# A change to a kernel

A Trainium2 kernel in raw Bass for eight cores. Each change is traced through the code before it is run; then its result is given, and at the end why.

## The inputs

From the reference program:

~~~python
kernel_name = 'mk_sandwich_d1_jaxref_4096_87aedc'
def setup_inputs(seed: int = 0):
    np.random.seed(seed)
    _w = jnp.asarray
    def _L0_attn_setup():
        import jax, jax.numpy as jnp
        import numpy as np
        BLOCK_H = 32
        BLOCK_W = 32
        N_FEAT = 4096
        K_FEAT = 4096
        key = jax.random.key(seed)
        k1, k2, k3 = jax.random.split(key, 3)
        data = jax.random.normal(k1, (4, 1024, K_FEAT), dtype=jnp.float32)
        weight = jax.random.normal(k2, (N_FEAT, K_FEAT), dtype=jnp.float32) * 0.02
        nb, kb = (N_FEAT // BLOCK_H, K_FEAT // BLOCK_W)
        block_pattern = jax.random.randint(k3, (nb, kb), 0, 2, dtype=jnp.int32)
        mask = jnp.repeat(jnp.repeat(block_pattern, BLOCK_H, axis=0), BLOCK_W, axis=1)
        return {'data': data, 'weight': weight, 'mask': mask}
    _L0_attn_in = _L0_attn_setup()
    def _L0_ffn_setup():
        import jax, jax.numpy as jnp
        import numpy as np
        N_EXPERTS = 28
        TOP_K = 2
        RANK = 8
        LORA_ALPHA = 16
        SCALING = LORA_ALPHA / RANK
        TEMP = 1.0
        key = jax.random.key(seed)
        ks = jax.random.split(key, 5)
        B, S, D_IN, D_OUT = (4, 2048, 4096, 4096)
        x = jax.random.normal(ks[0], (B, S, D_IN), dtype=jnp.float32)
        base_W = jax.random.normal(ks[1], (D_OUT, D_IN), dtype=jnp.float32) * (1.0 / np.sqrt(D_IN))
        gate_W = jax.random.normal(ks[2], (N_EXPERTS, D_IN), dtype=jnp.float32) * (1.0 / np.sqrt(D_IN))
        lora_A = jax.random.normal(ks[3], (N_EXPERTS, RANK, D_IN), dtype=jnp.float32) * (1.0 / np.sqrt(D_IN))
        lora_B = jax.random.normal(ks[4], (N_EXPERTS, D_OUT, RANK), dtype=jnp.float32) * 0.01
        return {'x': x, 'base_W': base_W, 'gate_W': gate_W, 'lora_A': lora_A, 'lora_B': lora_B}
    _L0_ffn_in = _L0_ffn_setup()
    _d = {
        "L0_attn_data": _L0_attn_in["data"],
        "L0_attn_weight": _L0_attn_in["weight"],
        "L0_attn_mask": _L0_attn_in["mask"],
        "L0_ffn_base_W": _L0_ffn_in["base_W"],
        "L0_ffn_gate_W": _L0_ffn_in["gate_W"],
        "L0_ffn_lora_A": _L0_ffn_in["lora_A"],
        "L0_ffn_lora_B": _L0_ffn_in["lora_B"],
    }
    _x0 = _d["L0_attn_data"]
    _d["L0_attn_data"] = jax.random.normal(jax.random.fold_in(jax.random.key(seed), 1), (1, 16384, 4096), dtype=_x0.dtype)
    del _x0
    return _d
~~~

## The kernel

This version passes the check below. Parts that the changes do not touch are left out, as marked.

~~~python
import numpy as np
import ml_dtypes
import concourse.bass as bass
import concourse.mybir as mybir
from concourse.bass_utils import run_bass_kernel_spmd
F32 = mybir.dt.float32
BF16 = mybir.dt.bfloat16
I32 = mybir.dt.int32
AF = mybir.ActivationFunctionType
ALU = mybir.AluOpType
AX = mybir.AxisListType
NEG_BIG = -1e30
EPS = 1e-5
RSQRT_SEED = 1597463007.0
D = 4096
T = 2048
NT = 16
KC = 32
SW = 512
NW = 256
# ... lines 21 to 23 left out
AGW = ER + NE
SCALING = 2.0
SLOT = 16 * SW
G0 = list(range(0, 8))
# ... lines 28 to 33 stand in the diff
        self.nw = nw
        self.col = col
        self.pieces = pieces
        self.tiles = tiles
# ... lines 38 to 49 stand in the diff
    for w, tiles in [(w, G0) for w in range(7)] + [(7, ALL)] + [
# ... lines 51 to 61 left out
JA, AG_ITEM, JB = jobs()
LAST_ITEM = JB[-2].pieces[1][0]
# ... lines 64 to 76 stand in the diff
            ages = {w: max(i for i in range(item) if slot_of[i] == w) for w in range(3)}
# ... lines 78 to 80 left out
    for item, where in enumerate(slot_of):
        same = [i for i in range(item) if slot_of[i] == where]
        out.append((where, same[-1] if same else None, len(same)))
# ... lines 84 to 116 stand in the diff
                yield "th", None, [t]
# ... lines 118 to 121 left out
    for job in JB[:8]:
        for sub in job.subs[:2]:
# ... lines 124 to 131 left out
    for sub in JB[7].subs[2:]:
        yield "tg", None, sub
        yield "b", JB[7], sub
    for job in JB[8:-2]:
        for sub in job.subs:
            yield "b", job, sub
    for job in JB[-2:]:
# ... lines 139 to 141 left out
        for job in JB[-2:]:
            yield "b", job, [t]
def narrow(job):
    return job.nw == NW
def direct(job):
    return job in JB[-2:]
class Count:
    def __init__(self):
        self.unit_free = []
# ... lines 151 to 155 left out
        self.rows_done = {}
# ... lines 157 to 163 stand in the diff
                self.rows_done[kind, tiles[0]] = ev
# ... lines 165 to 174 left out
            else:
                for t in tiles:
                    ev += 1
# ... lines 178 to 185 stand in the diff
                    self.mm_of[kind, job.n0, t] = m
                if tiles[-1] == job.tiles[-1]:
                    if len(job.pieces) == 2:
                        first += 1
                        self.item_free[job.pieces[0][0]] = ("ra", first)
# ... lines 191 to 201 stand in the diff
    ag = agf.reshape(KC, 128, AGW).transpose(1, 0, 2)
    lbf = np.zeros((256, D), dtype=f)
    lbf[:ER] = loraB.transpose(0, 2, 1).reshape(ER, D)
# ... lines 205 to 212 stand in the diff
                lb=c(lb, dtype=f).reshape(8, 128, 2 * SW),
                id=idm)
def build(nc, io):
    x_ap, xp_ap, y_ap = io["x"], io["xp"], io["y"]
    wtn, wtw, mk, bw = io["wtn"], io["wtw"], io["mk"], io["bw"]
    ag, lb, id_ap = io["ag"], io["lb"], io["id"]
    stg = {"a": nc.dram_tensor("stga", [NT, 128, D], BF16).ap(),
           "b": nc.dram_tensor("stgb", [NT, 128, D], BF16).ap()}
# ... lines 221 to 223 left out
    sb = lambda name, shape, dt: st_.enter_context(nc.sbuf_tensor(name, shape, dt))
    sem = lambda name: st_.enter_context(nc.semaphore(name))
# ... lines 226 to 234 stand in the diff
    bm = sb("bm", [128, 128], F32)
    msum = sb("msum", [128, 128], F32)
    bst = sb("bst", [128, 48], F32)
    sst = sb("sst", [128, 600], F32)
    ps = [st_.enter_context(nc.psum_tensor(f"ps{i}", [128, 512], F32))
# ... lines 240 to 247 stand in the diff
                    ("k2", 4 * NE)):
        off[name] = cur
        cur += n
    assert cur <= 600
    gx = sb("gx", [128, 64], F32)
    goff = {"d": 0, "e": 4, "o": 8, "p1": 12, "p2": 16, "t": 20, "c1": 24,
            "c2": 28, "t3": 32}
    def S(name, i=0, n=1):
        return sst[:, off[name] + i:off[name] + i + n]
    def G(name, i=0, n=1):
        return gx[:, goff[name] + i:goff[name] + i + n]
    def slot(t):
        return xT[:, t * D:(t + 1) * D]
    def lhsT(t, k):
        return xT[:, t * D + k * 128:t * D + (k + 1) * 128]
    def slot3(t):
        return slot(t).rearrange("p (k z) -> p k z", k=KC, z=128)
    def wslot(item, n=SLOT):
        where = PLACE[item][0]
        if where == LAST_SLOT:
            return xT[:, 6 * D:8 * D]
# ... lines 269 to 287 stand in the diff
        b = n % NXR
        return misc[:, b * 2048:(b + 1) * 2048].bitcast(F32)
# ... lines 290 to 295 stand in the diff
    def lbt(j):
# ... lines 297 to 309 left out
    OUT = out_buffers()
    def fo(n):
# ... lines 312 to 321 stand in the diff
    s_x1w = pair("s_x1w"); c_tg = sem("c_tg")
    s_z = [sem(f"s_z{i}") for i in range(3)]
    s_fx = [sem(f"s_fx{i}") for i in range(3)]
    s_out = [sem(f"s_out{i}") for i in range(4)]
# ... lines 326 to 336 stand in the diff
            eng.wait_ge(free_sem[what], n)
# ... lines 338 to 342 left out
    NPIECE = 64
    with nc.Block() as block:
        @block.gpsimd
# ... lines 346 to 356 stand in the diff
                    g.wait_ge(c_mm, CNT.mm_of["b", JB[7].n0, G0[-1]])
                elif before is not None:
                    what, n = CNT.item_free[before]
                    g.wait_ge(free_sem[what], n)
# ... lines 361 to 371 stand in the diff
                    g.wait_ge(c_mm, CNT.jobs_out["b", before.n0,
                                                 before.tiles[-1]])
                else:
                    g.wait_ge(c_mr, NPIECE)
                g.dma_start(lbt(j), lb[JB[j].n0 // SW]).then_inc(s_lb[j % 2], 16)
            def b_piece(j, h):
                item = JB[j].pieces[h][0]
                weights(item, wslot(item), bw[JB[j].n0 // SW][h])
            def b_job(j):
# ... lines 381 to 416 stand in the diff
                a_piece(JA[j], 1)
# ... lines 418 to 431 left out
            b_piece(n - 1, 1)
# ... lines 433 to 449 stand in the diff
            def load_xr(t, c):
                n = t * 4 + c
# ... lines 452 to 457 stand in the diff
                                         c * 1024:(c + 1) * 1024]
# ... lines 459 to 502 left out
        def _(pe):
# ... lines 504 to 506 left out
            def bank(n):
                return ps[n % BANKS]
            def piece_ready(kind, item):
# ... lines 510 to 512 left out
                if kind == "a":
                    pe.wait_ge(c_wm, item + 1)
                else:
                    where, _, uses = PLACE[item]
                    pe.wait_ge(s_w[where], 16 * (uses + 1))
            def token_ready(kind, t):
# ... lines 519 to 525 stand in the diff
                for i, t in enumerate(tiles):
                    z8 = (t % 8) * 256
                    for c in range(2):
                        z = (c * 4 + i) * 128
                        ins = pe.transpose(
                            bank(n)[:].bitcast(BF16)[:, z:z + 128],
# ... lines 532 to 565 stand in the diff
                elif kind == "h":
# ... lines 567 to 577 left out
                else:
# ... lines 579 to 581 left out
                    for h, (item, k0, k1) in enumerate(job.pieces):
# ... lines 583 to 588 left out
                        for i, t in enumerate(tiles):
# ... lines 590 to 599 left out
                            if last and low:
                                wait_use(pe, s_lb, j)
                                if ("g", t) not in seen:
                                    seen.add(("g", t))
                                    pe.wait_ge(c_ev, CNT.rows_done["tg", t])
# ... lines 605 to 610 left out
                            if last:
                                ins.then_inc(c_mm, 1)
# ... lines 613 to 633 stand in the diff
                sc.wait_ge(c_ev, CNT.sub_done["b", t])
                for q in range(2):
                    n = 2 * t + q
                    b, uses = OUT[n]
                    if uses:
                        sc.wait_ge(s_out[b], 16 * uses)
# ... lines 640 to 648 stand in the diff
                if kind == "tg":
                    tg += 1
                    sc.wait_ge(c_tg, tg)
                    z = (tiles[0] % 8) * 128
                    sc.activation(
# ... lines 654 to 656 left out
                            "p (k z) -> p k z", k=2, z=512),
# ... lines 658 to 667 stand in the diff
                        sc.activation(slot(t)[:, q * 1024:(q + 1) * 1024],
                                      ps[u % BANKS][:].bitcast(BF16), AF.Copy
# ... lines 670 to 678 stand in the diff
                        sc.wait_ge(c_d, t // 4 + 1)
                        sc.activation(G("e", 0, 4), G("d", 0, 4), AF.Exp
                                      ).then_inc(c_e, 1)
                    u += 1
# ... lines 683 to 689 stand in the diff
                        if direct(job):
# ... lines 691 to 699 stand in the diff
                        sc.activation(p, p, AF.Square,
                                      accum_out=qcol[:, col:col + 1]
                                      ).then_inc(c_ev, 1)
                        ev += 1
                        u += 1
                        if direct(job):
# ... lines 706 to 708 left out
                                final(t - 1)
# ... lines 710 to 729 stand in the diff
            def vf(ins):
                ins.then_inc(c_v, 1)
                nv["n"] += 1
            def vw():
                v.wait_ge(c_v, nv["n"])
            def rsqrt(out, n):
                vw()
                vf(v.tensor_scalar(S("hv", 0, n), S("v1", 0, n), -0.5, None,
                                   ALU.mult))
                vf(v.tensor_scalar(out.bitcast(I32), S("v1", 0, n).bitcast(I32),
                                   -0.5, RSQRT_SEED, ALU.mult, ALU.add))
                for _ in range(3):
                    vw()
                    vf(v.tensor_tensor(S("t4", 0, n), out, out, ALU.mult))
                    vw()
                    vf(v.tensor_tensor(S("t4", 0, n), S("t4", 0, n),
                                       S("hv", 0, n), ALU.mult))
                    vw()
                    vf(v.scalar_tensor_tensor(out, S("t4", 0, n), 1.5, out,
# ... lines 749 to 758 stand in the diff
                                    AX.X, ALU.add).then_inc(c_mr, 1)
                v.wait_ge(c_mr, q0 + n)
                vf(v.tensor_scalar(bm[:, 2 * q0:2 * (q0 + n)],
                                   msum[:, 2 * q0:2 * (q0 + n)], 0.0, None,
                                   ALU.is_gt))
            def masked(job, h):
                item, k0, k1 = job.pieces[h]
                w3 = wslot(item).rearrange("p (k n) -> p k n", k=k1 - k0,
                                           n=job.nw)
# ... lines 768 to 775 stand in the diff
                        c = job.n0 // 32 + b
                        ins = v.tensor_scalar(w3[:, p0:p1, b * 32:(b + 1) * 32],
# ... lines 778 to 793 stand in the diff
                def cols(a):
                    return a[:, t0 * NCA:(t0 + n) * NCA].rearrange(
                        "p (t c) -> p t c", t=n, c=NCA)[:, :, 0:nc_]
                vf(v.tensor_reduce(S("asum", 0, n), cols(acol), AX.X, ALU.add))
                vf(v.tensor_reduce(S("qsum", 0, n), cols(qcol), AX.X, ALU.add))
                vw()
                vf(v.tensor_scalar(S("mu", 0, n), S("asum", 0, n), 1.0 / D,
                                   None, ALU.mult))
                vw()
                vf(v.tensor_tensor(S("t4", 0, n), S("mu", 0, n),
                                   S("mu", 0, n), ALU.mult))
                vw()
                vf(v.scalar_tensor_tensor(S("v1", 0, n), S("qsum", 0, n),
                                          1.0 / D, S("t4", 0, n), ALU.mult,
# ... lines 808 to 816 stand in the diff
                                              S("t4", 0, n), ALU.max, ALU.add))
                else:
                    vf(v.tensor_scalar(S("v1", 0, n), S("v1", 0, n), 0.0, EPS,
                                       ALU.max, ALU.add))
                rsqrt(S(rname, t0, n), n)
                vw()
                vf(v.scalar_tensor_tensor(S(mname, t0, n), S("mu", 0, n), -1.0,
                                          S(rname, t0, n), ALU.mult, ALU.mult))
# ... lines 825 to 847 left out
                vf(v.tensor_scalar(S("v1"), S("mv", 2 * (t % 2) + 1), EPS, None,
                                   ALU.add))
                rsqrt(S("r1", t % 2), 1)
                vw()
            def rows(t):
                wait_use(v, s_x1w, t)
# ... lines 854 to 868 stand in the diff
                    lg = S("lg", i * NE, NE)
                    v.wait_ge(c_hs, t + 1)
# ... lines 871 to 950 left out
            def last(t):
                v.wait_ge(s_fx[t % 3], 16 * (t // 3 + 1))
                for q in range(2):
                    n = 2 * t + q
                    v.wait_ge(c_fa, n - 15)
                    v.tensor_tensor(fo(n), fo(n),
                                    fx(t)[:, 2048 * q:2048 * (q + 1)],
# ... lines 958 to 1012 stand in the diff
# ... lines 1013 to 1029 left out
def kernel(L0_attn_data, L0_attn_weight, L0_attn_mask, L0_ffn_base_W,
           L0_ffn_gate_W, L0_ffn_lora_A, L0_ffn_lora_B):
    n_cores = 8
# ... lines 1033 to 1039 stand in the diff
        np.asarray(L0_ffn_base_W, dtype=np.float32),
        np.asarray(L0_ffn_gate_W, dtype=np.float32),
        np.asarray(L0_ffn_lora_A, dtype=np.float32),
        np.asarray(L0_ffn_lora_B, dtype=np.float32))
# ... lines 1044 to 1046 left out
    io["x"] = nc.dram_tensor("x", [T, D], F32, kind="ExternalInput").ap()
    io["xp"] = nc.dram_tensor("xp", [T, D], F32, kind="ExternalInput").ap()
    io["y"] = nc.dram_tensor("y", [T, D], F32, kind="ExternalOutput").ap()
    for nm, dt_ in (("wtn", F32), ("wtw", F32), ("mk", I32), ("bw", F32),
                    ("ag", F32), ("lb", F32), ("id", BF16)):
        io[nm] = nc.dram_tensor(nm, list(host[nm].shape), dt_,
# ... lines 1053 to 1063 left out
~~~

## The check

Each version is built for the chip and then run in the instruction-level simulator with its race detector on. The run must end, and the outputs must be finite and agree with the reference within bounds. A version can fail by a data race, a semaphore race, a deadlock, NaN or inf, wrong values, a read of memory that it has not written, or a refusal by the build. The simulator fills memory that was never written with NaN and refuses most reads of bytes that still belong to an earlier tile.

## Change 1, to the kernel above

~~~diff
--- before.py
+++ after.py
@@ -28,6 +28,7 @@
 G1 = list(range(8, 16))
 ALL = G0 + G1
 BANKS = 8
+NARROW = 4
 class Job:
     def __init__(self, n0, nw, col, pieces, tiles, sub=4):
         self.n0 = n0
@@ -38,12 +39,12 @@
         self.subs = [tiles[i:i + sub] for i in range(0, len(tiles), sub)]
 def jobs():
     a, b, n = [], [], 0
-    for j in range(2):
+    for j in range(NARROW):
         a.append(Job(j * NW, NW, j, [(n, 0, 32)], ALL))
         n += 1
-    for w, tiles in ((1, ALL), (2, ALL), (3, ALL), (4, G0), (5, G0), (6, G0),
+    for w, tiles in ((2, ALL), (3, ALL), (4, G0), (5, G0), (6, G0),
                      (7, ALL), (6, G1), (5, G1), (4, G1)):
-        a.append(Job(w * SW, SW, w + 1, [(n, 0, 16), (n + 1, 16, 32)], tiles))
+        a.append(Job(w * SW, SW, w + 2, [(n, 0, 16), (n + 1, 16, 32)], tiles))
         n += 2
     ag = [n]
     n += 1
@@ -64,13 +65,11 @@
 MISC_SLOT = 3
 LAST_SLOT = 4
 def places():
-    last_misc = JA[7].pieces[1][0]
+    last_misc = JA[8].pieces[1][0]
     slot_of = []
     for item in range(LAST_ITEM):
-        if item < 2:
-            slot_of.append(item)
-        elif item < last_misc:
-            slot_of.append([MISC_SLOT, 2, 0, 1][(item - 2) % 4])
+        if item < last_misc:
+            slot_of.append([0, 1, 2, MISC_SLOT][item % 4])
         elif item == last_misc:
             slot_of.append(MISC_SLOT)
         else:
@@ -84,33 +83,32 @@
     return out, last_misc
 PLACE, LAST_MISC = places()
 PACE = {2: (7, 11), 3: (7, 15), 4: (6, 11), 5: (6, 15), 6: (5, 11), 7: (5, 15)}
-NCA = 9
+NCA = 10
 NCB = 8
-WARM_TO = 5
-WARM = 16
-SHARED = 7
-AHEAD = 8
-BACKLOG = {7: [0, 1, 2, 3], 9: [4, 5, 6, 7], 11: [8, 9], 13: [10, 11],
-           15: [12, 13, 14, 15]}
+FIRST = """s0 0.0 s1 s2 1.0 s3 2.0 3.0 0.1 1.1 2.1 s4 3.1 s5 4.0 s6 4.1 s7 5.0
+5.1 6.0 6.1 7.0 7.1 0.2 1.2 2.2 s8 3.2 4.2 s9 5.2 s10 6.2 7.2 s11 8.0 8.1 s12
+9.0 9.1 s13 10.0 10.1 s14 11.0 11.1 s15 12.0 8.2 13.0 9.2 14.0 10.2 15.0 12.1
+13.1 14.1 15.1 11.2 12.2 13.2 14.2 15.2""".split()
 BEHIND = ({2: [0], 3: [1], 4: [2], 5: [3, 4], 6: [5], 7: [6, 7]},
           {3: [8], 4: [9], 5: [10], 6: [11, 12], 7: [13], 8: [14], 9: [15]})
 def steps():
-    done = 1
-    yield "tp", None, [0]
-    for t in range(NT):
-        while done < NT and done <= t + (1 if t < 4 else 2):
-            yield "tp", None, [done]
-            done += 1
-        yield "a", JA[0], [t]
-        for e in BACKLOG.get(t, []):
-            yield "a", JA[1], [e]
-    for job in JA[2:8]:
-        for sub in job.subs:
+    for word in FIRST:
+        if word[0] == "s":
+            yield "sm", None, [int(word[1:])]
+        else:
+            t, c = word.split(".")
+            yield "a", JA[int(c)], [int(t)]
+    for sub in JA[3].subs:
+        yield "a", JA[3], sub
+    for job in JA[4:9]:
+        for i, sub in enumerate(job.subs):
             yield "a", job, sub
-    for sub in JA[8].subs[:2]:
-        yield "a", JA[8], sub
+            if job in JA[4:6] and i % 2:
+                yield "vs", None, [4 * (2 * JA.index(job) - 8 + i // 2)]
+    for sub in JA[9].subs[:2]:
+        yield "a", JA[9], sub
     n = 0
-    for job in JA[8:]:
+    for job in JA[9:]:
         for sub in job.subs[-2:]:
             yield "a", job, sub
             for t in BEHIND[0].get(n, []):
@@ -157,7 +155,11 @@
         self.mm_of = {}
         ev = hu = m = first = st = 0
         for kind, job, tiles in steps():
-            if kind in ("tp", "th"):
+            if kind == "sm":
+                self.unit_free.append(("r0", tiles[0] + 1))
+            elif kind == "vs":
+                self.unit_free.append(("v0", tiles[0] // 4 + 1))
+            elif kind == "th":
                 for _ in range(4):
                     ev += 1
                     self.unit_free.append(("ev", ev))
@@ -178,8 +180,7 @@
                     m += 1
                     self.unit_free.append(("ev", ev))
                     self.out_of[kind, job.n0, t] = ev
-                    if not narrow(job) or m % 2:
-                        st += 1
+                    st += 1
                     if not direct(job):
                         self.store_of[kind, t] = st - 1
                     self.sub_done[kind, t] = ev
@@ -191,11 +192,22 @@
                     self.item_free[job.pieces[-1][0]] = ("mm", m)
                     self.jobs_out[kind, job.n0, tiles[-1]] = m
 CNT = Count()
+def units_of(what):
+    out, n = {}, 0
+    for kind, job, tiles in steps():
+        if kind == what:
+            out[tiles[0]] = n
+        n += (4 if kind == "th" else
+              1 if kind in ("tg", "sm", "vs") else len(tiles))
+    return out
+SUM_UNIT = units_of("sm")
+VAR_UNIT = units_of("vs")
 def host_layouts(W, mask, baseW, gateW, loraA, loraB):
     f = np.float32
     wp = W.reshape(8, SW, 128, 32).transpose(0, 2, 3, 1)
-    wtn = np.stack([wp[0][:, :, j * NW:(j + 1) * NW] for j in range(2)])
-    wtw = wp[1:].reshape(7, 128, 2, 16, SW).transpose(0, 2, 1, 3, 4)
+    wtn = np.stack([wp[j // 2][:, :, j % 2 * NW:(j % 2 + 1) * NW]
+                    for j in range(NARROW)])
+    wtw = wp[2:].reshape(6, 128, 2, 16, SW).transpose(0, 2, 1, 3, 4)
     mk = mask.reshape(8, 16, 32, 128, 32).transpose(0, 3, 1, 2, 4)
     bw = baseW.reshape(8, SW, 2, 16, 128).transpose(0, 2, 4, 3, 1)
     agf = np.concatenate([loraA.reshape(ER, D).T, gateW.T], axis=1)
@@ -205,8 +217,8 @@
     lb = lbf.reshape(2, 128, 8, SW).transpose(2, 1, 0, 3)
     idm = np.asarray(np.eye(128).astype(ml_dtypes.bfloat16))
     c = np.ascontiguousarray
-    return dict(wtn=c(wtn, dtype=f).reshape(2, 128, 32 * NW),
-                wtw=c(wtw, dtype=f).reshape(7, 2, 128, 16 * SW),
+    return dict(wtn=c(wtn, dtype=f).reshape(NARROW, 128, 32 * NW),
+                wtw=c(wtw, dtype=f).reshape(6, 2, 128, 16 * SW),
                 mk=c(mk, dtype=np.int32).reshape(8, 128, 16 * 1024),
                 bw=c(bw, dtype=f).reshape(8, 2, 128, 16 * SW),
                 ag=c(ag, dtype=f).reshape(128, KC * AGW),
@@ -226,9 +238,12 @@
     pair = lambda n: [sem(n + "0"), sem(n + "1")]
     xT = sb("xT", [128, NT * D], BF16)
     ring = sb("ring", [128, 3 * SLOT], BF16)
-    misc = sb("misc", [128, 12288], BF16)
+    misc = sb("misc", [128, 16384], BF16)
     evs = sb("evs", [128, 2 * 1024], BF16)
-    reg = sb("reg", [128, 4096], BF16)
+    reg = misc[:, 12288:16384]
+    ones = sb("ones", [128, 128], BF16)
+    sqp = sb("sqp", [128, 4 * 128], F32)
+    sqt = sb("sqt", [128, 128], F32)
     ident = sb("ident", [128, 128], BF16)
     acol = sb("acol", [128, NT * NCA], F32)
     qcol = sb("qcol", [128, NT * NCA], F32)
@@ -240,8 +255,8 @@
           for i in range(BANKS)]
     off = {}
     cur = 0
-    for name, n in (("mv", 4), ("v1", 4), ("hv", 4), ("t4", 4), ("mv0", 2 * NT),
-                    ("nm0", NT), ("asum", 4), ("qsum", 4), ("mu", 4),
+    for name, n in (("mv", 4), ("v1", 4), ("hv", 4), ("t4", 4), ("v0", NT),
+                    ("one", 1), ("asum", 4), ("qsum", 4), ("mu", 4),
                     ("rA", NT), ("mrA", NT), ("r1", 2), ("fr", 1), ("rB", NT),
                     ("mrB", NT), ("lg", 4 * NE), ("m8", 32), ("i1", 8),
                     ("i2", 8), ("z1", NE), ("z2", NE), ("k1", 4 * NE),
@@ -269,19 +284,16 @@
         if where == MISC_SLOT:
             return misc[:, 0:n]
         return ring[:, where * SLOT:where * SLOT + n]
-    XSET = [0, 1, 2] * 4 + [0, 1, 0, 1]
+    XSET = [0, 1, 2, 3, 0, 1, 2, 3, 0, 1, 2, 4, 0, 2, 4, 0]
     def xprev(t):
         same = [e for e in range(t) if XSET[e] == XSET[t]]
         return same[-1] if same else None
     def xuse(t):
         return sum(XSET[e] == XSET[t] for e in range(t))
-    LAST_IN_MISC = max(t for t in range(NT) if XSET[t] == 0)
-    LAST_IN_RING = max(t for t in range(NT) if XSET[t] == 1)
-    assert LAST_IN_MISC == 14 and LAST_IN_RING == 15
     def xf(t):
-        return (misc[:, 0:8192], ring[:, 2 * SLOT:3 * SLOT], xT[:, 12 * D:14 * D])[XSET[t]].bitcast(F32)
-    def xn(t):
-        return (misc[:, 8192:12288], slot(15), slot(14))[XSET[t]]
+        return (misc[:, 0:8192], xT[:, 12 * D:14 * D], xT[:, 14 * D:16 * D],
+                ring[:, 2 * SLOT:3 * SLOT], misc[:, 8192:16384])[XSET[t]].bitcast(F32)
+    sqb = misc[:, 8192:12288].bitcast(F32)
     NXR = 5
     hfb = misc[:, 10240:12288]
     def xr(n):
@@ -290,6 +302,8 @@
     def mpiece(q):
         if q < 8:
             return xT[:, 8 * D + q * 2048:8 * D + (q + 1) * 2048]
+        if q < 16:
+            return misc[:, 8192 + (q % 4) * 2048:8192 + (q % 4 + 1) * 2048]
         return reg[:, (q % 2) * 2048:(q % 2 + 1) * 2048]
     def hbt(g):
         return reg[:, 0:2048] if g == 0 else misc[:, 0:2048]
@@ -312,10 +326,11 @@
         b = OUT[n][0]
         z = misc[:, 2048 + 4096 * b:2048 + 4096 * (b + 1)] if b < 2 else slot(n // 2)
         return z.bitcast(F32)
-    s_w = [sem(f"s_w{i}") for i in range(5)]; s_wa = sem("s_wa")
+    s_w = [sem(f"s_w{i}") for i in range(5)]
+    s_na = [sem(f"s_na{i}") for i in range(NARROW)]
     s_m = pair("s_m"); s_lb = pair("s_lb")
-    s_x = [sem(f"s_x{i}") for i in range(3)]
-    s_me = [sem(f"s_me{i}") for i in range(8)]
+    s_x = [sem(f"s_x{i}") for i in range(5)]
+    s_me = [sem(f"s_me{i}") for i in range(16)]
     s_st = [sem(f"s_st{i}") for i in range(4)]; s_id = sem("s_id")
     s_y = [sem(f"s_y{i}") for i in range(2)]
     s_xr = [sem(f"s_xr{i}") for i in range(NXR)]
@@ -326,11 +341,13 @@
     c_fr = sem("c_fr"); c_fa = sem("c_fa")
     c_tp = sem("c_tp"); c_mm = sem("c_mm"); c_hs = sem("c_hs")
     c_ra = sem("c_ra"); c_ev = sem("c_ev"); c_hu = sem("c_hu")
-    c_xn = sem("c_xn"); c_xq = sem("c_xq"); c_r0 = sem("c_r0"); c_mr = sem("c_mr")
+    c_xc = sem("c_xc"); c_sm = sem("c_sm"); c_r0 = sem("c_r0"); c_mr = sem("c_mr")
+    c_on = sem("c_on"); c_sq = sem("c_sq"); c_sr = sem("c_sr"); c_vs = sem("c_vs")
+    c_v0 = sem("c_v0")
     c_wm = sem("c_wm"); c_v = sem("c_v"); c_x1 = sem("c_x1")
     c_h = sem("c_h"); c_d = sem("c_d")
     c_e = sem("c_e"); c_y = sem("c_y")
-    free_sem = {"ev": c_ev, "hu": c_hu, "hs": c_hs, "ra": c_ra, "mm": c_mm}
+    free_sem = {"r0": c_r0, "v0": c_v0, "ev": c_ev, "hu": c_hu, "hs": c_hs, "ra": c_ra, "mm": c_mm}
     def wait_bank(eng, u):
         if u >= BANKS:
             what, n = CNT.unit_free[u - BANKS]
@@ -346,11 +363,32 @@
         def _(g):
             def mask_of(q0, n):
                 for q in range(q0, q0 + n):
-                    if q >= 10:
-                        g.wait_ge(c_mr, q - 1)
+                    if q == 12:
+                        g.wait_ge(c_r0, max(t for t in range(NT) if XSET[t] == 4) + 1)
+                    if q >= 16:
+                        g.wait_ge(c_mr, max(q - 1, 16))
                     g.dma_start(mpiece(q), mk[q // 8][:, (q % 8) * 2048:
                                                       (q % 8 + 1) * 2048]
-                                ).then_inc(s_me[q] if q < 8 else s_m[q % 2], 16)
+                                ).then_inc(s_me[q] if q < 16 else s_m[q % 2], 16)
+            def token_rows(t):
+                if xprev(t) is not None:
+                    g.wait_ge(c_r0, xprev(t) + 1)
+                elif XSET[t] == 4:
+                    g.wait_ge(c_mr, 12)
+                g.dma_start(xf(t), xp_ap[t * 128:(t + 1) * 128, :]
+                            ).then_inc(s_x[XSET[t]], 16)
+            def columns(c):
+                item = JA[c].pieces[0][0]
+                where, _, uses = PLACE[item]
+                w = wslot(item)
+                if c == 2:
+                    g.wait_ge(c_r0, max(t for t in range(NT) if XSET[t] == 3) + 1)
+                if c == 3:
+                    g.wait_ge(c_r0, max(t for t in range(NT) if XSET[t] == 0) + 1)
+                g.dma_start(w[:, 0:SLOT // 2], wtn[c][:, 0:SLOT // 2]
+                            ).then_inc(s_na[c], 16)
+                g.dma_start(w[:, SLOT // 2:SLOT], wtn[c][:, SLOT // 2:SLOT]
+                            ).then_inc(s_w[where], 16)
             def weights(item, dst, src):
                 where, before, _ = PLACE[item]
                 if item == LAST_ITEM:
@@ -361,11 +399,7 @@
                 g.dma_start(dst, src).then_inc(s_w[where], 16)
             def a_piece(job, h):
                 item = job.pieces[h][0]
-                if job.nw == NW:
-                    src = wtn[job.n0 // NW]
-                else:
-                    src = wtw[job.n0 // SW - 1][h]
-                weights(item, wslot(item), src)
+                weights(item, wslot(item), wtw[job.n0 // SW - 2][h])
             def low_rank(j):
                 if j >= 2:
                     before = JB[j - 2]
@@ -381,36 +415,28 @@
                 low_rank(j)
                 b_piece(j, 0)
                 b_piece(j, 1)
-            def normalised(t):
-                g.wait_ge(c_r0, t + 1)
-                g.wait_ge(c_tp, 4 * (xprev(t) + 1))
-                g.tensor_scalar(xn(t)[:, 2048:4096], xf(t)[:, 2048:4096],
-                                S("nm0", t), None, ALU.add).then_inc(c_xq, 1)
+            token_rows(0)
             mask_of(0, 4)
-            g.dma_start(ring[:, 0:SLOT // 2], wtn[0][:, 0:SLOT // 2]).then_inc(s_wa, 16)
-            g.dma_start(ring[:, SLOT // 2:SLOT], wtn[0][:, SLOT // 2:SLOT]
-                        ).then_inc(s_w[0], 16)
-            for t in range(NT):
-                if t == 3:
-                    mask_of(4, 4)
-                    a_piece(JA[1], 0)
-                if t >= SHARED:
-                    normalised(t)
-                if t == 4:
-                    mask_of(8, 2)
-                if t in (8, 10, 12):
-                    mask_of(t + 2, 2)
-                if t == LAST_IN_MISC:
-                    g.wait_ge(c_xn, LAST_IN_MISC + 1)
-                    g.wait_ge(c_xq, LAST_IN_MISC + 1 - SHARED)
-                    a_piece(JA[2], 0)
-            g.wait_ge(c_xn, LAST_IN_RING + 1)
-            g.wait_ge(c_xq, LAST_IN_RING + 1 - SHARED)
-            a_piece(JA[2], 1)
+            columns(0)
+            for t in range(1, 4):
+                token_rows(t)
+            mask_of(4, 4)
+            columns(1)
+            for t in range(4, 8):
+                token_rows(t)
+            mask_of(8, 4)
+            columns(2)
+            for t in range(8, NT):
+                token_rows(t)
+            mask_of(12, 4)
+            columns(3)
             mask_of(16, 8)
-            a_piece(JA[3], 0)
-            made = 24
-            for j in range(3, len(JA)):
+            a_piece(JA[4], 0)
+            a_piece(JA[4], 1)
+            mask_of(24, 8)
+            a_piece(JA[5], 0)
+            made = 32
+            for j in range(5, len(JA)):
                 if made < NPIECE:
                     mask_of(made, 8)
                     made += 8
@@ -433,17 +459,6 @@
         @block.sync
         def _(sy):
             sy.dma_start(ident[:], id_ap).then_inc(s_id, 16)
-            for t in range(NT):
-                if xprev(t) is not None:
-                    sy.wait_ge(c_xn, xprev(t) + 1)
-                    if xprev(t) >= SHARED:
-                        sy.wait_ge(c_xq, xprev(t) + 1 - SHARED)
-                if t == 1:
-                    sy.wait_ge(s_me[2], 16)
-                if t == 2:
-                    sy.wait_ge(s_w[0], 16)
-                sy.dma_start(xf(t), xp_ap[t * 128:(t + 1) * 128, :]
-                             ).then_inc(s_x[XSET[t]], 16)
             def load_y(t):
                 wait_store(sy, CNT.store_of["a", t])
                 sy.dma_start(slot(t), stg["a"][t]).then_inc(s_y[t % 2], 16)
@@ -452,6 +467,8 @@
                 if n == 0:
                     what, m = CNT.item_free[LAST_MISC]
                     sy.wait_ge(free_sem[what], m)
+                if n == 4:
+                    sy.wait_ge(c_sr, 2 * NT)
                 if n >= NXR:
                     sy.wait_ge(c_x1, n - NXR + 1)
                 sy.dma_start(xr(n), x_ap[t * 128:(t + 1) * 128,
@@ -519,7 +536,10 @@
                 if (kind, t) in seen:
                     return
                 seen.add((kind, t))
-                pe.wait_ge(c_ev, CNT.rows_done["tp" if kind == "a" else "th", t])
+                if kind == "a":
+                    pe.wait_ge(c_r0, t + 1)
+                else:
+                    pe.wait_ge(c_ev, CNT.rows_done["th", t])
             def turn_gated(n, tiles):
                 pe.wait_ge(c_hu, tiles[-1] + 1)
                 wait_bank(pe, n)
@@ -532,34 +552,42 @@
                             hfb[:, z8 + c * 128:z8 + (c + 1) * 128],
                             ident[:])
                 ins.then_inc(c_tg, 1)
-            def warm(n):
-                wait_bank(pe, n)
-                for k in range(WARM):
-                    pe.matmul(bank(n)[:], lhsT(0, k), slot(0)[:, 0:512],
-                              start=True, stop=True)
             gated = None
             for kind, job, tiles in steps():
                 if kind == "tg":
                     gated = (u, tiles)
                     u += 1
-                elif kind in ("tp", "th"):
+                elif kind == "sm":
                     t = tiles[0]
-                    if kind == "tp":
-                        if t == 0:
-                            pe.wait_ge(s_id, 16)
-                        pe.wait_ge(c_xn, t + 1)
-                        rows = xn(t)
-                    else:
-                        pe.wait_ge(c_h, t + 1)
-                        rows = slot(t)
+                    if t == 0:
+                        pe.wait_ge(c_on, 2)
+                    pe.wait_ge(c_xc, t + 1)
+                    wait_bank(pe, u)
+                    for k in range(KC):
+                        ins = pe.matmul(bank(u)[:, 0:128], ones[:], lhsT(t, k),
+                                        start=(k == 0), stop=(k == KC - 1))
+                    ins.then_inc(c_sm, 1)
+                    u += 1
+                elif kind == "vs":
+                    pe.wait_ge(c_sr, 2 * (tiles[0] + 4))
+                    wait_bank(pe, u)
+                    for i in range(4):
+                        ins = pe.matmul(bank(u)[:, i:i + 1],
+                                        sqp[:, i * 128:(i + 1) * 128], S("one"),
+                                        start=True, stop=True)
+                    ins.then_inc(c_vs, 1)
+                    u += 1
+                elif kind == "th":
+                    t = tiles[0]
+                    if t == 0:
+                        pe.wait_ge(s_id, 16)
+                    pe.wait_ge(c_h, t + 1)
                     for q in range(4):
                         wait_bank(pe, u)
-                        if kind == "tp" and q == 2 and t >= SHARED:
-                            pe.wait_ge(c_xq, t + 1 - SHARED)
                         for k in range(8):
                             ins = pe.transpose(
                                 bank(u)[:].bitcast(BF16)[:, k * 128:(k + 1) * 128],
-                                rows[:, (8 * q + k) * 128:(8 * q + k + 1) * 128],
+                                slot(t)[:, (8 * q + k) * 128:(8 * q + k + 1) * 128],
                                 ident[:])
                         ins.then_inc(c_tp, 1)
                         u += 1
@@ -613,21 +641,30 @@
                             elif tiles[-1] == job.tiles[-1] and t == tiles[-1]:
                                 ins.then_inc(c_ra, 1)
                     u += len(tiles)
-                    if job is JA[0] and tiles[0] <= WARM_TO:
-                        warm(u)
         @block.scalar
         def _(sc):
             u = 0
             tp = 0
             m = 0
             ev = 0
-            def normalised(t):
-                sc.wait_ge(c_r0, t + 1)
-                if xprev(t) is not None:
-                    sc.wait_ge(c_tp, 4 * (xprev(t) + 1))
-                n = 2048 if t >= SHARED else D
-                sc.activation(xn(t)[:, 0:n], xf(t)[:, 0:n], AF.Identity,
-                              bias=S("nm0", t)).then_inc(c_xn, 1)
+            def rounded(t):
+                sc.wait_ge(s_x[XSET[t]], 16 * (xuse(t) + 1))
+                if t == 8:
+                    sc.wait_ge(c_mr, 8)
+                if t == 12:
+                    sc.wait_ge(c_r0, max(e for e in range(NT) if XSET[e] == 1) + 1)
+                if t == 14:
+                    sc.wait_ge(c_r0, max(e for e in range(NT) if XSET[e] == 2) + 1)
+                sc.activation(slot(t), xf(t), AF.Copy).then_inc(c_xc, 1)
+            def squares(n):
+                t, h = n // 2, n % 2
+                sc.wait_ge(c_r0, NT)
+                if n == 0:
+                    sc.wait_ge(c_mr, 16)
+                else:
+                    sc.wait_ge(c_sr, n)
+                sc.activation(sqb, slot(t)[:, 2048 * h:2048 * (h + 1)], AF.Square
+                              ).then_inc(c_sq, 1)
             def final(t):
                 sc.wait_ge(c_fr, t - 7)
                 sc.wait_ge(s_z[t % 3], 16 * (t // 3 + 1))
@@ -640,9 +677,7 @@
                     sc.activation(fo(n), fz(t)[:, 2048 * q:2048 * (q + 1)],
                                   AF.Identity, bias=S("mrB", t),
                                   scale=S("rB", t)).then_inc(c_fa, 1)
-            def ahead(t):
-                return min(t + 1 if t < AHEAD else t + 2, NT - 1)
-            normalised(0)
+            rounded(0)
             tg = 0
             d = 0
             for kind, job, tiles in steps():
@@ -658,10 +693,14 @@
                         AF.Copy).then_inc(c_ev, 1)
                     ev += 1
                     u += 1
-                elif kind in ("tp", "th"):
+                elif kind == "sm":
+                    if tiles[0] + 1 < NT:
+                        rounded(tiles[0] + 1)
+                    u += 1
+                elif kind == "vs":
+                    u += 1
+                elif kind == "th":
                     t = tiles[0]
-                    if kind == "tp" and 8 <= t < 12:
-                        sc.wait_ge(c_mr, 2 * (t - 7))
                     for q in range(4):
                         tp += 1
                         sc.wait_ge(c_tp, tp)
@@ -670,9 +709,6 @@
                                       ).then_inc(c_ev, 1)
                         ev += 1
                         u += 1
-                    if kind == "tp":
-                        for e in range(ahead(t - 1) + 1, ahead(t) + 1):
-                            normalised(e)
                 elif kind == "h":
                     t = tiles[0]
                     if t % 4 == 3:
@@ -683,7 +719,6 @@
                 else:
                     for t in tiles:
                         col = t * NCA + job.col
-                        half = m % 2 if narrow(job) else 0
                         m += 1
                         sc.wait_ge(c_mm, m)
                         p = ps[u % BANKS][:, 0:job.nw]
@@ -691,9 +726,9 @@
                             sc.wait_ge(c_y, 2 * (t - 2))
                             out = fz(t)[:, job.n0:job.n0 + job.nw]
                         else:
-                            if half == 0 and d >= 4:
+                            if d >= 4:
                                 sc.wait_ge(s_st[d % 4], 16 * (d // 4))
-                            e0 = (d % 4) * SW + half * NW
+                            e0 = (d % 4) * SW
                             out = evs[:, e0:e0 + job.nw]
                         sc.activation(out, p, AF.Copy,
                                       accum_out=acol[:, col:col + 1])
@@ -710,20 +745,15 @@
                             if job is JB[-1] and t == G1[-1]:
                                 final(t)
                             continue
-                        if narrow(job) and half == 0:
-                            first = t
-                            continue
-                        if narrow(job):
-                            src = evs[:, e0 - NW:e0 + NW].rearrange(
-                                "p (a n) -> p a n", a=2, n=NW)
-                            dst = stg[kind][first:t + 1, :,
-                                            job.n0:job.n0 + NW].transpose([1, 0, 2])
-                        else:
-                            src = evs[:, e0:e0 + SW]
-                            dst = stg[kind][t][:, job.n0:job.n0 + SW]
+                        src = evs[:, e0:e0 + job.nw]
+                        dst = stg[kind][t][:, job.n0:job.n0 + job.nw]
                         sc.wait_ge(c_ev, ev)
                         sc.dma_start(dst, src).then_inc(s_st[d % 4], 16)
                         d += 1
+                        if job in JA[4:6] and (t // 4) % 2 == 0:
+                            e = 16 * (JA.index(job) - 4) + 8 * (t // 8) + 2 * (t % 4)
+                            squares(e)
+                            squares(e + 1)
         @block.vector
         def _(v):
             nv = {"n": 0}
@@ -749,10 +779,10 @@
                                               ALU.add, ALU.mult))
             def mask_of(q0, n):
                 for q in range(q0, q0 + n):
-                    if q < 8:
+                    if q < 16:
                         v.wait_ge(s_me[q], 16)
                     else:
-                        v.wait_ge(s_m[q % 2], 16 * (q // 2 - 3))
+                        v.wait_ge(s_m[q % 2], 16 * (q // 2 - 7))
                     v.tensor_reduce(msum[:, 2 * q:2 * q + 2],
                                     mpiece(q).rearrange("p (b z) -> p b z",
                                                         b=2, z=1024),
@@ -768,8 +798,8 @@
                 where, _, uses = PLACE[item]
                 vw()
                 parts = [(0, k1 - k0, s_w[where], 16 * (uses + 1))]
-                if item == 0:
-                    parts = [(0, 16, s_wa, 16), (16, 32, s_w[0], 16)]
+                if narrow(job):
+                    parts = [(0, 16, s_na[item], 16), (16, 32, s_w[where], 16)]
                 for p0, p1, signal, value in parts:
                     v.wait_ge(signal, value)
                     for b in range(job.nw // 32):
@@ -778,16 +808,31 @@
                                               w3[:, p0:p1, b * 32:(b + 1) * 32],
                                               bm[:, c:c + 1], None, ALU.mult)
                 ins.then_inc(c_wm, 1)
-            def token_stats(t):
-                v.wait_ge(s_x[XSET[t]], 16 * (xuse(t) + 1))
-                for c in range(8):
-                    vf(v.bn_stats(bst[:, 6 * c:6 * c + 6],
-                                  xf(t)[:, 512 * c:512 * (c + 1)]))
-                vw()
-                vf(v.bn_aggr(S("mv0", 2 * t, 2), bst[:]))
-                vw()
-                v.tensor_scalar(S("nm0", t), S("mv0", 2 * t), -1.0, None,
-                                ALU.mult).then_inc(c_r0, 1)
+            def centred(t):
+                v.wait_ge(c_sm, t + 1)
+                v.scalar_tensor_tensor(
+                    slot3(t), ps[SUM_UNIT[t] % BANKS][:, 0:128].unsqueeze(1
+                                                       ).to_broadcast([128, KC, 128]),
+                    -1.0 / D, xf(t).rearrange("p (k z) -> p k z", k=KC, z=128),
+                    ALU.mult, ALU.add).then_inc(c_r0, 1)
+            def square_sums(g4):
+                for n in range(8 * g4, 8 * g4 + 8):
+                    i, h = (n // 2) % 4, n % 2
+                    if n % 8 == 0 and g4:
+                        v.wait_ge(c_vs, g4)
+                    v.wait_ge(c_sq, n + 1)
+                    sums = sqp[:, i * 128:(i + 1) * 128]
+                    v.tensor_reduce(sqt[:] if h else sums,
+                                    sqb.rearrange("p (k z) -> p z k", k=16, z=128),
+                                    AX.X, ALU.add).then_inc(c_sr, 1)
+                    if h:
+                        v.wait_ge(c_sr, n + 1)
+                        vf(v.tensor_tensor(sums, sums, sqt[:], ALU.add))
+                        vw()
+            def first_var(g4):
+                v.wait_ge(c_vs, g4 + 1)
+                v.tensor_scalar(S("v0", 4 * g4, 4), ps[VAR_UNIT[4 * g4] % BANKS][:, 0:4],
+                                1.0 / D, None, ALU.mult).then_inc(c_v0, 1)
             def out_stats(kind, tiles, nc_, rname, mname):
                 v.wait_ge(c_ev, CNT.sub_done[kind, tiles[-1]])
                 t0, n = tiles[0], len(tiles)
@@ -808,9 +853,8 @@
                                           ALU.subtract))
                 vw()
                 if kind == "a":
-                    var0 = S("mv0", 2 * t0, 2 * n).rearrange(
-                        "p (t c) -> p t c", t=n, c=2)[:, :, 1:2]
-                    vf(v.tensor_scalar(S("t4", 0, n).unsqueeze(2), var0, EPS,
+                    v.wait_ge(c_v0, 4)
+                    vf(v.tensor_scalar(S("t4", 0, n), S("v0", t0, n), EPS,
                                        EPS * EPS, ALU.mult, ALU.add))
                     vw()
                     vf(v.scalar_tensor_tensor(S("v1", 0, n), S("v1", 0, n), 0.0,
@@ -854,15 +898,7 @@
                 v.tensor_scalar(slot(t), slot(t), S("mv", 2 * (t % 2)),
                                 S("r1", t % 2), ALU.subtract,
                                 ALU.mult).then_inc(c_h, 1)
-            def unit_of_h():
-                out, n = {}, 0
-                for kind, job, tiles in steps():
-                    if kind == "h":
-                        out[tiles[0]] = n
-                    n += (4 if kind in ("tp", "th") else
-                          1 if kind == "tg" else len(tiles))
-                return out
-            hu = unit_of_h()
+            hu = units_of("h")
             def gates(tiles):
                 for i, t in enumerate(tiles):
                     p = ps[hu[t] % BANKS]
@@ -958,55 +994,72 @@
                                     ALU.add).then_inc(c_y, 1)
             vf(v.memset(S("i1", 0, 8), NEG_BIG))
             vf(v.memset(S("i2", 0, 8), NEG_BIG))
-            token_stats(0)
-            mask_of(0, 4)
-            token_stats(1)
+            v.memset(ones[:], 1.0).then_inc(c_on, 1)
+            v.memset(S("one"), 1.0).then_inc(c_on, 1)
+            mask_of(0, 1)
+            centred(0)
+            mask_of(1, 3)
             masked(JA[0], 0)
-            token_stats(2)
+            centred(1)
+            centred(2)
             mask_of(4, 2)
-            token_stats(3)
-            mask_of(6, 1)
-            token_stats(4)
-            mask_of(7, 1)
-            token_stats(5)
-            token_stats(6)
+            centred(3)
+            mask_of(6, 2)
             masked(JA[1], 0)
-            for t in range(7, NT):
-                token_stats(t)
-                if t in (8, 10, 12, 14):
-                    mask_of(t, 2)
+            for t in range(4, 7):
+                centred(t)
+            mask_of(8, 4)
+            centred(7)
             masked(JA[2], 0)
-            masked(JA[2], 1)
+            for t in range(8, NT):
+                centred(t)
+            mask_of(12, 4)
+            masked(JA[3], 0)
             mask_of(16, 8)
-            masked(JA[3], 0)
+            masked(JA[4], 0)
+            masked(JA[4], 1)
             mask_of(24, 8)
-            made = 32
-            for j in range(3, 8):
-                masked(JA[j], 1)
-                masked(JA[j + 1], 0)
-                if made < NPIECE:
-                    mask_of(made, 8)
-                    made += 8
+            masked(JA[5], 0)
+            square_sums(0)
+            masked(JA[5], 1)
+            first_var(0)
+            square_sums(1)
+            mask_of(32, 8)
+            first_var(1)
+            masked(JA[6], 0)
+            masked(JA[6], 1)
+            square_sums(2)
+            mask_of(40, 8)
+            first_var(2)
+            square_sums(3)
+            mask_of(48, 8)
+            first_var(3)
+            masked(JA[7], 0)
+            masked(JA[7], 1)
+            mask_of(56, 8)
+            masked(JA[8], 0)
             masked(JA[8], 1)
             masked(JA[9], 0)
+            masked(JA[9], 1)
+            masked(JA[10], 0)
             between(0)
             between(1)
             rows(0)
-            masked(JA[9], 1)
+            masked(JA[10], 1)
             between(2)
             rows(1)
-            masked(JA[10], 0)
+            masked(JA[11], 0)
             between(3)
             rows(2)
             between(4)
             rows(3)
-            masked(JA[10], 1)
-            masked(JA[11], 0)
+            masked(JA[11], 1)
+            masked(JA[12], 0)
             between(5)
             rows(4)
             between(6)
             rows(5)
-            masked(JA[11], 1)
+            masked(JA[12], 1)
             between(7)
             rows(6)
             rows(7)
@@ -1033,7 +1086,7 @@
     x = np.ascontiguousarray(
         np.asarray(L0_attn_data, dtype=np.float32).reshape(-1, D))
     xp = np.ascontiguousarray(
-        x.reshape(-1, 128, 32).transpose(0, 2, 1)).reshape(-1, D)
+        x.reshape(-1, 128, 128, 32).transpose(0, 2, 3, 1)).reshape(-1, D)
     host = host_layouts(
         np.asarray(L0_attn_weight, dtype=np.float32),
         np.asarray(L0_attn_mask, dtype=np.int32),
~~~

### Trace

1. Hunks in the diff's order.
   - `NARROW = 4`: four 256-wide A jobs. Wide jobs start at w=2 with column w+2, so JA has 13 entries.
   - `places()`: items rotate over slots 0, 1, 2, 3, and `last_misc` is `JA[8].pieces[1]`.
   - `NCA` 10; `FIRST`; new steps "sm" and "vs" replace "tp".
   - `Count`: units freed by `r0` and `v0`; one store per tile.
   - Host layouts `wtn` (4) and `wtw` (6).
   - SBUF: `misc` widened and `reg` placed inside it; new `ones`, `sqp`, `sqt`; `v0` and `one` in `sst`.
   - `XSET` with five places; `sqb`; `mpiece` for q 8..15.
   - Semaphores `s_na`, `c_xc`, `c_sm`, `c_on`, `c_sq`, `c_sr`, `c_vs`, `c_v0`.
   - GpSimd, sync, PE, ACT and DVE streams rewritten; `xp` permuted to feature-major.

2. Space in bytes per partition: xT 131072, ring 49152, misc 32768, evs 4096, ones 256, sqp 2048, sqt 512, ident 256, acol and qcol 1280, bm and msum 1024, bst 192, sst 2400, gx 256. The total is 225312 of 229376. The old total was 222368, so growth is 2944, leaving 4064. Any reserve the allocator takes is not printed. The passing total already exceeds 208 KiB, so a full 16 KiB reserve is not in force here.

3. Layout. `xp` becomes [tile, p, k, token] with feature 32p+k, and `wp` uses [p, k, n]. `lhsT(t,k)` is therefore features by tokens, with no transpose needed. `wtn[2]` is `wp[1][:, :, 0:256]` at n0=512, and `wtw` is indexed w-2 from `wp[2:]`. Columns 0..9 fit `NCA`. All agree.

4. Does `FIRST` cover every unit? Columns 0, 1 and 2 each list tiles 0..15, and every `sN` precedes tile N (`s15` precedes `12.0`, `13.0`, `15.0`). It is complete.

5. Token buffers. Set 1 holds tokens 1, 5, 9 in slots 12-13, and `rounded(12)` waits `c_r0 >= 10`. Set 2 ends with token 13 in slots 14-15, and `rounded(14)` waits 14. Mask pieces 0..7 occupy slots 8-11, and `rounded(8)` waits `c_mr` 8. Token 11 goes over pieces 8..11 after `c_mr` 12; piece 12 waits `c_r0` 15. `columns(2)` waits 8 and `columns(3)` waits 16. Each reuse has its wait.

6. Could the first phase stall? At unit 17 (`s7`) PE needs unit 9 (`1.1`), evicted before ACT blocks in `rounded(8)`. `rounded(8)` needs `token_rows(8)`, behind `columns(2)` at `c_r0 >= 8`. That needs `centred(7)`, which needs only `s7` and mask pieces 8..11. `rounded(14)` needs `centred(13)`, whose `s13` (unit 41) needs unit 33 (`6.2`), already evicted. This phase moves.

7. Operand legality. `centred` takes one PSUM input, broadcast over k, and one SBUF input; the Trainium skill's PSUM page allows one tensor input from PSUM for a VectorE instruction. `slot(t)` is overwritten only after `c_sm`, and PE rereads it after `c_r0`. The four "vs" matmuls each use `start=True` on separate columns of one bank without accumulating, so clearing bits loses nothing.

8. Square sums: is every `sqp` write ordered before PE reads it? ACT does `squares(0..7)` behind the JA[4] evictions of tiles 0..3. DVE runs n=0..7. At n=7, i=3 and h=1:
   `v.tensor_reduce(sqt[:] if h else sums, ...).then_inc(c_sr, 1)`
   raises `c_sr` to 8. Only then come `v.wait_ge(c_sr, n + 1)` and `vf(v.tensor_tensor(sums, sums, sqt[:], ALU.add))`. That add writes `sqp[:, 384:512]` and raises `c_v`, not `c_sr`.
   PE's "vs" for tiles[0]=0 runs `pe.wait_ge(c_sr, 2 * (tiles[0] + 4))`, which is 8, then reads `sqp[:, i * 128:(i + 1) * 128]` for i=0..3.

9. Does another PE wait cover that add? `wait_bank` for this unit reaches eight units back, to the JA[4] tile 0 eviction, a `c_ev` value raised by ACT. The adds for i=0, 1, 2 precede later reduces through `vw()`, so `c_sr` 8 covers them. The i=3 add has nothing: its completion is known only through `c_v`, which PE does not wait on here. PE's matmul and DVE's add wait for the same `c_sr` increment. This is an unordered DVE write against a PE read. Groups 1, 2 and 3 have the same gap at counts 16, 24 and 32.

10. `sqb` reuse: `squares(n)` waits `c_sr >= n`, and DVE waits `c_sq >= n+1`. `squares(0)` waits `c_mr` 16, which frees pieces 12 and 13. These are ordered.

11. Mask and weight order afterwards. GpSimd issues `mask_of(24, 8)` and `a_piece(JA[5], 0)`, then at j=5 `mask_of(32, 8)` before `a_piece(JA[j], 1)`. Piece 34 waits `c_mr >= 33`. DVE runs `masked(JA[5], 0)`, `square_sums(0)`, `masked(JA[5], 1)`, and only later `mask_of(32, 8)`. `masked(JA[5], 1)` waits `s_w[3]` at 32 for item 7, which GpSimd issues after piece 39. `c_mr` stops at 32, so GpSimd and DVE wait on each other for ever. The old code reduced pieces 24..31 before `masked(JA[3], 1)`; the new order has lost that lead. This is a second, certain fault.

12. Which comes first? The deadlock closes when DVE reaches `masked(JA[5], 1)`, after `square_sums(0)` has finished. The read in step 9 needs only `c_sr` 8, raised inside `square_sums(0)`, and PE can reach it without item 7. The unordered pair is thus executed before the queues lock.

13. Remaining places. `c_ev` and store counts drop the "tp" and half-pair terms alike in `Count` and on ACT. `first_var` waits `c_vs`, and `out_stats` waits `c_v0` 4.

14. Both faults hold on every schedule: the missing order on `sqp` and the `c_mr`/`s_w[3]` cycle. The `sqp` accesses are met earlier in time, so a data race is the forecast, with the deadlock close behind if the checker reports stalls before races.

Verdict before the run: it fails with a data race (chance of passing: 3 in 100).

### Result

The version was refused by the build.

~~~text
AssertionError: ran out of SBUF while allocating tensor gx (dt.float32[128, 64]); need 256B, have 64B (base=229280, top=229344)
  line 1107, in kernel: build(nc, io)
  line 267, in build: gx = sb("gx", [128, 64], F32)
  line 236, in <lambda>: sb = lambda name, shape, dt: st_.enter_context(nc.sbuf_tensor(name, shape, dt))
~~~

## Trying a fix

The build stops at `gx`: it needs 256 B, and 64 B lie between base 229280 and top 229344, so 192 B are missing. The buffers printed before `gx` total 225056 B, so 4224 B are taken beyond them, which step 2 did not count. The change grew the total by 2944 B, with `sqt` (512 B) among the additions. `sqt` is scratch of DVE's square sums; the columns `lg` and `m8` of `sst` (112 and 32 floats) are likely idle until the gates, so it can live there. Steps 8 to 11 name two faults behind this one: `sqp` needs a count raised by its add, and pieces 32..39 must be reduced before `masked(JA[5], 1)`. The same slip holds for pieces 40..47 and `masked(JA[6], 1)`.

~~~diff
--- before.py
+++ after.py
@@ -244,5 +244,4 @@
     ones = sb("ones", [128, 128], BF16)
     sqp = sb("sqp", [128, 4 * 128], F32)
-    sqt = sb("sqt", [128, 128], F32)
     ident = sb("ident", [128, 128], BF16)
     acol = sb("acol", [128, NT * NCA], F32)
@@ -344,5 +343,5 @@
     c_xc = sem("c_xc"); c_sm = sem("c_sm"); c_r0 = sem("c_r0"); c_mr = sem("c_mr")
     c_on = sem("c_on"); c_sq = sem("c_sq"); c_sr = sem("c_sr"); c_vs = sem("c_vs")
-    c_v0 = sem("c_v0")
+    c_v0 = sem("c_v0"); c_sa = sem("c_sa")
     c_wm = sem("c_wm"); c_v = sem("c_v"); c_x1 = sem("c_x1")
     c_h = sem("c_h"); c_d = sem("c_d")
@@ -570,5 +569,5 @@
                     u += 1
                 elif kind == "vs":
-                    pe.wait_ge(c_sr, 2 * (tiles[0] + 4))
+                    pe.wait_ge(c_sa, tiles[0] + 4)
                     wait_bank(pe, u)
                     for i in range(4):
@@ -817,4 +816,5 @@
                     ALU.mult, ALU.add).then_inc(c_r0, 1)
             def square_sums(g4):
+                sqt = S("lg", 0, 128)
                 for n in range(8 * g4, 8 * g4 + 8):
                     i, h = (n // 2) % 4, n % 2
@@ -823,11 +823,11 @@
                     v.wait_ge(c_sq, n + 1)
                     sums = sqp[:, i * 128:(i + 1) * 128]
-                    v.tensor_reduce(sqt[:] if h else sums,
+                    v.tensor_reduce(sqt if h else sums,
                                     sqb.rearrange("p (k z) -> p z k", k=16, z=128),
                                     AX.X, ALU.add).then_inc(c_sr, 1)
                     if h:
                         v.wait_ge(c_sr, n + 1)
-                        vf(v.tensor_tensor(sums, sums, sqt[:], ALU.add))
-                        vw()
+                        v.tensor_tensor(sums, sums, sqt, ALU.add).then_inc(c_sa, 1)
+                        v.wait_ge(c_sa, n // 2 + 1)
             def first_var(g4):
                 v.wait_ge(c_vs, g4 + 1)
@@ -1022,13 +1022,13 @@
             masked(JA[5], 0)
             square_sums(0)
+            mask_of(32, 8)
             masked(JA[5], 1)
             first_var(0)
             square_sums(1)
-            mask_of(32, 8)
             first_var(1)
             masked(JA[6], 0)
+            mask_of(40, 8)
             masked(JA[6], 1)
             square_sums(2)
-            mask_of(40, 8)
             first_var(2)
             square_sums(3)
~~~

Moving `sqt` frees 512 B against the missing 192 B, so `gx` fits with 320 B left. `c_sa` counts one add per tile and PE waits for four per group, which orders `sqp`. Each group of eight mask pieces is now reduced before DVE waits for the weights queued behind it. The main risks are a hidden slip in the left-out GpSimd loop tail or the gates, and another fault that the refused build hid. Chance of passing: 66 in 100.

The patched version passed the check.

The build gets past `gx` and the check passes, so the shortage is cured; the patched version was not run on a chip. No run separated the `c_sa` hunks or the moved `mask_of` calls. Piece 39 asks only for 38 in `g.wait_ge(c_mr, max(q - 1, 16))`, so pieces 0..37 suffice, not all of 32..39. That `lg` and `m8` are idle was guessed at left-out lines. `sqt` loses storage of its own; `sst` and `gx` hold spare columns.

## Why change 1 failed

The allocator decides by its own total, not by the sum of the printed tensors against 224 KiB. Before the change 222368 + 4224 = 226592 B were taken, `gx` included, so 2752 B were free. The change asked for 2944 B, which is 192 B too many, and the message reports the same shortage at `gx`. What the 4224 B are is not printed.

The Trainium skill's SBUF page gives roughly 208 KiB as usable after descriptor scratch, which the passing kernel's total already exceeds. The build refuses the version, so nothing reaches a chip.

The trace in hindsight. Step 2 went wrong. Its sum, 225312, is correct, but it compared it with 229376, found 4064 B and noted that "Any reserve the allocator takes is not printed", then dropped the matter. It excluded only a full 16 KiB reserve; here the 4224 B beyond the printed tensors and the 32 B between the allocator's top and 229376 decide it. The passing kernel proved only that its own total fits, so the growth was unproven. The printed code also showed slack: with 28 experts the names in `sst` take 552 of 600 columns, and `goff` ends at 36 of the 64 in `gx`. The exact reserve had to come from the allocator's rules.

Step 14 then ranked two run-time faults above a build refusal, which comes before any run. Both still follow from the printed lines, though no run shows them: the `sqp` add that only `c_v` reports, and the cycle between `c_mr` and `s_w[3]`. The patched version has neither.

To carry over. When a change adds SBUF tensors to a kernel already within a few KiB of the limit, treat only the passing build's own total as proven to fit: count the allocator's own reserve before comparing the growth in bytes with the nominal 224 KiB, or free as many bytes elsewhere.
